# A change to a kernel

A Trainium2 kernel in Tile. Each change is traced through the code before it is run; then its result is given, and at the end why.

## The inputs

The reference program's inputs, by name, type and shape:

~~~text
L0_attn_src: float32 [4, 1024, 128]
L0_attn_ln1_g: float32 [128]
L0_attn_ln1_b: float32 [128]
L0_attn_ln2_g: float32 [128]
L0_attn_ln2_b: float32 [128]
L0_attn_W1: float32 [128, 512]
L0_attn_b1: float32 [512]
L0_attn_W2: float32 [512, 128]
L0_attn_b2: float32 [128]
L0_ffn_gate_w: float32 [8, 128]
L0_ffn_w1: float32 [8, 512, 128]
L0_ffn_b1: float32 [8, 512]
L0_ffn_w2: float32 [8, 128, 512]
L0_ffn_b2: float32 [8, 128]
L0_ffn_sw1: float32 [512, 128]
L0_ffn_sb1: float32 [512]
L0_ffn_sw2: float32 [128, 512]
L0_ffn_sb2: float32 [128]
L0_c: float32 [4, 128]
L0_wmod: float32 [128, 768]
~~~

## The kernel

This version passes the check below. Lines that stand in the diff are not repeated here, as marked.

~~~python
from contextlib import ExitStack
import concourse.bass as bass
import concourse.tile as tile
from concourse import mybir
from concourse._compat import with_exitstack
from concourse.masks import make_identity
F32 = mybir.dt.float32
BF16 = mybir.dt.bfloat16
AF = mybir.ActivationFunctionType
ALU = mybir.AluOpType
AX = mybir.AxisListType
P = 128
D = 128
B, S = 4, 1024
H, DH = 16, 8
W = 32
QT_N = 64
F = 512
NF = F // P
E = 8
BT = 4
TPB = S // P
NT = B * TPB
NBLK = NT // BT
EPS = 1e-5
MASKED = -1e9
@with_exitstack
def adaln_layer(
    ctx: ExitStack,
    tc: tile.TileContext,
    x,
    ln1_g,
    ln1_b,
    ln2_g,
    ln2_b,
    ffw1,
    ffb1,
    ffw2,
    ffb2,
    gate_t,
    w1_t,
    b1_t,
    w2_t,
    b2,
    c_t,
    wmod,
    out,
):
    nc = tc.nc
    cp = ctx.enter_context(tc.tile_pool(name="const", bufs=1))
    def const(name, shape, dtype=F32):
        return cp.tile(shape, dtype, tag=name, name=name)
    xr = const("xr", [P, NT, D])
    x_v = x.rearrange("b (t p) d -> b p t d", p=P)
    out_v = out.rearrange("b (t p) d -> b p t d", p=P)
    def load_x(b):
        nc.sync.dma_start(xr[:, b * TPB : (b + 1) * TPB, :], x_v[b])
    ct = const("ct", [P, B])
    nc.sync.dma_start(ct, c_t)
    wm = const("wm", [P, 6 * D])
    nc.sync.dma_start(wm, wmod)
    load_x(0)
    vecs = {}
    for name, src in (("g1", ln1_g), ("b1", ln1_b), ("g2", ln2_g), ("b2", ln2_b)):
        vecs[name] = const(f"ln_{name}", [P, D])
        nc.sync.dma_start(vecs[name], src.partition_broadcast(P))
    f1 = const("f1", [P, F])
    nc.sync.dma_start(f1, ffw1)
    f2 = const("f2", [P, NF, D])
    nc.sync.dma_start(f2, ffw2.rearrange("(c p) d -> p c d", p=P))
    fb1 = const("fb1", [P, NF])
    nc.sync.dma_start(fb1, ffb1)
    fb2 = const("fb2", [P, D])
    nc.sync.dma_start(fb2, ffb2.partition_broadcast(P))
    gate = const("gate", [P, E])
    nc.sync.dma_start(gate, gate_t)
    for b in range(1, B):
        load_x(b)
    b1e = const("b1e", [P, E + 1, NF])
    nc.sync.dma_start(b1e, b1_t)
    b2e = const("b2e", [E + 1, D])
    nc.sync.dma_start(b2e, b2)
    w1e = const("w1e", [P, E + 1, F])
    w2e = const("w2e", [P, E + 1, NF, D])
    for e in (E, *range(E)):
        nc.sync.dma_start(w1e[:, e, :], w1_t[e])
        nc.sync.dma_start(w2e[:, e, :, :], w2_t[e].rearrange("(c p) d -> p c d", p=P))
# ... lines 88 to 102 stand in the diff
        nc.gpsimd.memset(ml, 0.0)
        for qi, d in enumerate(starts):
            for sign in (1, -1):
                nc.gpsimd.affine_select(
                    out=ml[:, qi, :], in_=ml[:, qi, :], pattern=[[-sign, QT_N]],
# ... lines 108 to 146 stand in the diff
            nc.vector.bn_aggr(mv[:, t, :], st[:, t, :])
        nc.gpsimd.tensor_scalar(rs, mv[:, :, 1], EPS, None, ALU.add)
        nc.gpsimd.tensor_tensor(rs, rs, nhalf, ALU.pow)
        for t in range(BT):
# ... lines 151 to 465 stand in the diff
                nc.tensor.matmul(
                    py[:, t, :], lhsT=hg[:, c, cols], rhs=w2e[:, e, c, :],
                    start=c == 0, stop=c == NF - 1 and not shared,
                )
            if shared:
                nc.tensor.matmul(py[:, t, :], lhsT=wt[:, cols], rhs=b2e, start=False, stop=True)
        if shared:
            nc.vector.tensor_copy(acc, py)
            return
        for t in range(BT):
            nc.vector.scalar_tensor_tensor(
                acc[:, t, :], py[:, t, :], we[:, m * BT + t, e : e + 1], acc[:, t, :],
                ALU.mult, ALU.add,
            )
        if e == E - 1:
            b, half = divmod(m, TPB // BT)
            xs = xr[:, m * BT : (m + 1) * BT, :]
# ... lines 483 to 496 stand in the diff
    from concourse.bass_utils import run_bass_kernel_spmd
    a = {k: np.asarray(v) for k, v in inputs.items()}
    attn = lambda k: a["L0_attn_" + k]
    ffn = lambda k: a["L0_ffn_" + k]
    rows = lambda v: v.reshape(-1, NF, P).transpose(2, 0, 1)
    given = {
        "x": attn("src"),
        "ln1_g": attn("ln1_g"),
        "ln1_b": attn("ln1_b"),
        "ln2_g": attn("ln2_g"),
        "ln2_b": attn("ln2_b"),
        "ffw1": attn("W1"),
        "ffb1": attn("b1").reshape(NF, P).T,
        "ffw2": attn("W2"),
        "ffb2": attn("b2"),
        "gate_t": ffn("gate_w").T,
        "w1_t": np.concatenate([ffn("w1"), ffn("sw1")[None]]).transpose(0, 2, 1),
        "b1_t": rows(np.concatenate([ffn("b1"), ffn("sb1")[None]])),
        "w2_t": np.concatenate([ffn("w2"), ffn("sw2")[None]]).transpose(0, 2, 1),
        "b2": np.concatenate([ffn("b2"), ffn("sb2")[None]]),
        "c_t": a["L0_c"].T,
        "wmod": a["L0_wmod"],
    }
    nc = bacc.Bacc("TRN2", target_bir_lowering=False, num_devices=1)
    arrays, args = {}, []
    for name, v in given.items():
        v = np.ascontiguousarray(v)
        arrays[f"in_{name}"] = v
        args.append(
            nc.dram_tensor(f"in_{name}", v.shape, mybir.dt.from_np(v.dtype), kind="ExternalInput").ap()
        )
    args.append(nc.dram_tensor("out_0", (B, S, D), F32, kind="ExternalOutput").ap())
    with tile.TileContext(nc) as tc:
        adaln_layer(tc, *args)
    r = run_bass_kernel_spmd(nc, [arrays], core_ids=[0])
    return r.results[0]["out_0"]
~~~

## The check

Each version is built for the chip and then run in the instruction-level simulator with its race detector on. The run must end, and the outputs must be finite and agree with the reference within bounds. A version can fail by a data race, a semaphore race, a deadlock, NaN or inf, wrong values, a read of memory that it has not written, or a refusal by the build. The simulator fills memory that was never written with NaN and refuses most reads of bytes that still belong to an earlier tile. Tile gives a tile its slot at its first write; tiles of one tag take their slots in the order in which the code first writes them, while other ready work may be reordered; a deadlock over slots is found when the kernel is built. The race detector takes semaphore waits and drains, with what follows from them, as order. Queue order serves between TensorE's matmuls and transposes, except in the row-tile case below; on another engine it does not order a compute instruction's write after an earlier compute instruction's read, whatever the distance. It also counts as data races, when nothing orders them, two engines on one PSUM bank and 32-partition quadrant, reads included; two matmuls from different row tiles of one tiling mode into one bank and quadrant; and two Pool instructions in which different Q7 cores both read or both write the same 16 partitions, the cores being counted from each operand's start partition. A wait on an engine's compute instruction covers its earlier compute instructions. Most reads of SBUF or PSUM bytes last written under another tensor's name are refused, padding included.

## Change 1, to the kernel above

~~~diff
--- before.py
+++ after.py
@@ -88,15 +88,14 @@
     ident = const("ident", [P, P])
     make_identity(nc, ident)
     identb = const("identb", [P, P], BF16)
-    nc.vector.tensor_copy(identb, ident)
+    nc.scalar.copy(identb, ident)
     nhalf = const("nhalf", [P, BT])
     nc.gpsimd.memset(nhalf, -0.5)
-    tri = const("tri", [P, E, E])
-    nc.gpsimd.memset(tri, 1.0)
-    nc.gpsimd.affine_select(
-        out=tri, in_=tri, pattern=[[1, E], [-1, E]], compare_op=ALU.is_gt,
-        fill=0.0, base=0, channel_multiplier=0,
-    )
+    v9s = [const(f"v9{i}", [P, TPB, H, DH + 1]) for i in range(2)]
+    for v9 in v9s:
+        nc.gpsimd.memset(v9[:, :, :, DH : DH + 1], 1.0)
+    we = const("we", [P, NT, E + 1])
+    nc.gpsimd.memset(we[:, :, E : E + 1], 1.0)
     masks = []
     for v, starts in enumerate(((0, -W), (-W, -W), (-W, -2 * W))):
         ml = const(f"maskl{v}", [P, 2, QT_N], BF16)
@@ -108,39 +107,63 @@
                     compare_op=ALU.is_ge, fill=MASKED, base=W + sign * d, channel_multiplier=sign,
                 )
         masks.append(ml)
-    shifts = []
-    for v, d in enumerate((0, -W, -2 * W)):
-        sh = const(f"shift{v}", [QT_N + 3 * H, H, P], BF16)
-        nc.gpsimd.memset(sh, 1.0)
-        parts = sh[QT_N : QT_N + 3 * H, :, :]
-        nc.gpsimd.memset(parts, 0.0)
-        for part in range(3):
-            nc.gpsimd.affine_select(
-                out=parts, in_=parts, pattern=[[-1, H], [0, P]], compare_op=ALU.not_equal,
-                fill=1.0, base=-H * part, channel_multiplier=1,
-            )
-        rows = sh[0:QT_N, :, :]
-        nc.gpsimd.memset(rows, 0.0)
-        for sign in (1, -1):
-            nc.gpsimd.affine_select(
-                out=rows, in_=rows, pattern=[[0, H], [sign, P]], compare_op=ALU.is_ge,
-                fill=MASKED, base=W + sign * d, channel_multiplier=-sign,
-            )
-        shifts.append(sh)
     blk = const("blk", [P, 4])
     nc.vector.tensor_reduce(
         blk, ident.rearrange("p (g j d) -> p j g d", j=4, d=DH), AX.XY, ALU.max
     )
+    RQ = QT_N + 3 * H
+    seed = const("seed", [RQ, 3, P], BF16)
+    nc.gpsimd.memset(seed, 0.0)
+    for part in range(3):
+        nc.gpsimd.affine_select(
+            out=seed[QT_N:RQ, 0, 0:H], in_=seed[QT_N:RQ, 0, 0:H], pattern=[[-1, H]],
+            compare_op=ALU.not_equal, fill=1.0, base=-H * part, channel_multiplier=1,
+        )
+    shifts = []
+    for v, d in enumerate((0, -W, -2 * W)):
+        rows = seed[0:QT_N, v, :]
+        for sign in (1, -1):
+            nc.gpsimd.affine_select(
+                out=rows, in_=rows, pattern=[[sign, P]], compare_op=ALU.is_ge,
+                fill=MASKED, base=W + sign * d, channel_multiplier=-sign,
+            )
+        sh = const(f"shift{v}", [RQ, H, P], BF16)
+        nc.scalar.copy(sh[0:QT_N, :, :], rows.unsqueeze(1).to_broadcast([QT_N, H, P]))
+        nc.scalar.copy(
+            sh[QT_N:RQ, :, :], seed[QT_N:RQ, 0, 0:H].unsqueeze(2).to_broadcast([3 * H, H, P])
+        )
+        shifts.append(sh)
+    tri = const("tri", [P, E, E])
+    nc.gpsimd.memset(tri, 1.0)
+    nc.gpsimd.affine_select(
+        out=tri, in_=tri, pattern=[[1, E], [-1, E]], compare_op=ALU.is_gt,
+        fill=0.0, base=0, channel_multiplier=0,
+    )
+    npads = []
+    for i in range(2):
+        pad = const(f"npad{i}", [P, RQ], BF16)
+        for q in range(2):
+            rows = slice(q * QT_N, (q + 1) * QT_N)
+            nc.vector.tensor_copy(pad[rows, 0:QT_N], identb[rows, rows])
+        npads.append(pad)
     gball = const("gball", [P, B, D])
     h2t = const("h2t", [P, NT * P])
-    we = const("we", [P, NT, E + 1])
-    nc.gpsimd.memset(we, 1.0)
     def bcast(v, n=BT):
         return v.unsqueeze(1).to_broadcast([P, n, D])
-    def normalise(pool, dst, src, tag):
-        st = pool.tile([P, BT, 6], F32, tag="st", name=f"st_{tag}")
-        mv = pool.tile([P, BT, 2], F32, tag="mv", name=f"mv_{tag}")
-        rs = pool.tile([P, BT], F32, tag="rs", name=f"rs_{tag}")
+    one = ctx.enter_context(tc.tile_pool(name="one", bufs=1))
+    two = ctx.enter_context(tc.tile_pool(name="two", bufs=2))
+    small = ctx.enter_context(tc.tile_pool(name="small", bufs=3))
+    psb = ctx.enter_context(tc.tile_pool(name="psb", bufs=3, space=bass.MemoryType.PSUM))
+    pss = ctx.enter_context(tc.tile_pool(name="pss", bufs=1, space=bass.MemoryType.PSUM))
+    shared_bank = ctx.enter_context(tc.tile_pool(name="psq", bufs=1, space=bass.MemoryType.PSUM)).tile(
+        [P, 512], F32, tag="shared", name="shared_bank"
+    )
+    def bank(name, shape=None):
+        return pss.tile(shape or [P, 512], F32, tag="bank", name=name)
+    def normalise(dst, src, tag):
+        st = small.tile([P, BT, 6], F32, tag="st", name=f"st_{tag}")
+        mv = small.tile([P, BT, 2], F32, tag="mv", name=f"mv_{tag}")
+        rs = small.tile([P, BT], F32, tag="rs", name=f"rs_{tag}")
         for t in range(BT):
             nc.vector.bn_stats(st[:, t, :], src[:, t, :])
         for t in range(BT):
@@ -151,315 +174,300 @@
             nc.vector.tensor_scalar(
                 dst[:, t, :], src[:, t, :], mv[:, t, 0:1], rs[:, t : t + 1], ALU.subtract, ALU.mult
             )
-    with ExitStack() as ph:
-        one = ph.enter_context(tc.tile_pool(name="one", bufs=1))
-        two = ph.enter_context(tc.tile_pool(name="two", bufs=2))
-        small = ph.enter_context(tc.tile_pool(name="small", bufs=4))
-        psb = ph.enter_context(tc.tile_pool(name="psb", bufs=3, space=bass.MemoryType.PSUM))
-        pss = ph.enter_context(tc.tile_pool(name="pss", bufs=2, space=bass.MemoryType.PSUM))
-        def bank(name):
-            return pss.tile([P, 512], F32, tag="bank", name=name)
-        v9s, npads = [], []
-        for i in range(2):
-            v9 = one.tile([P, TPB, H, DH + 1], F32, tag=f"v9{i}", name=f"v9{i}")
-            nc.gpsimd.memset(v9, 1.0)
-            v9s.append(v9)
-            pad = one.tile([P, QT_N + 3 * H], BF16, tag=f"npad{i}", name=f"npad{i}")
-            for q in range(2):
-                rows = slice(q * QT_N, (q + 1) * QT_N)
-                nc.vector.tensor_copy(pad[rows, 0:QT_N], identb[rows, rows])
-            npads.append(pad)
-        sc = one.tile([P, B], F32, tag="sc", name="sc")
-        nc.scalar.activation(sc, ct, AF.Silu)
-        batches = {}
-        blocks = {}
-        kept = {}
-        def prep_batch(b):
-            cb = two.tile([P, P], F32, tag="cb", name=f"cb{b}", bufs=1)
-            nc.vector.tensor_copy(cb, sc[:, b : b + 1].to_broadcast([P, P]))
-            mod = two.tile([P, 6, D], F32, tag="mod", name=f"mod{b}")
-            for half in range(2):
-                pm = bank(f"pm{b}_{half}")
-                cols = slice(half * 3 * D, (half + 1) * 3 * D)
-                nc.tensor.matmul(pm[:, : 3 * D], lhsT=cb, rhs=wm[:, cols], start=True, stop=True)
-                nc.vector.tensor_copy(
-                    mod[:, 3 * half : 3 * half + 3, :].rearrange("p a d -> p (a d)"), pm[:, : 3 * D]
-                )
-            for a in (1, 4):
-                nc.vector.tensor_scalar(mod[:, a, :], mod[:, a, :], 1.0, None, ALU.add)
-            for a, dst in ((2, mod[:, 2, :]), (5, gball[:, b, :])):
-                g = mod[:, a, :]
-                pos = two.tile([P, D], F32, tag="pos", name=f"pos{b}_{a}", bufs=1)
-                neg = two.tile([P, D], F32, tag="neg", name=f"neg{b}_{a}", bufs=1)
+    sc = const("sc", [P, B])
+    nc.scalar.activation(sc, ct, AF.Silu)
+    batches = {}
+    heads = {}
+    def modulation(b):
+        cb = one.tile([P, P], F32, tag="pos", name=f"cb{b}")
+        nc.vector.tensor_copy(cb, sc[:, b : b + 1].to_broadcast([P, P]))
+        mod = two.tile([P, 2, 2, D], F32, tag="mod", name=f"mod{b}", bufs=3)
+        gates = one.tile([P, 2, D], F32, tag="gates", name=f"gates{b}")
+        ag = two.tile([P, 2, D], F32, tag="ag", name=f"ag{b}", bufs=3)
+        batches[b] = mod, ag
+        def product(half):
+            pm = bank(f"pm{b}_{half}")
+            cols = slice(half * 3 * D, (half + 1) * 3 * D)
+            nc.tensor.matmul(pm[:, : 3 * D], lhsT=cb, rhs=wm[:, cols], start=True, stop=True)
+            nc.vector.tensor_copy(mod[:, half, 0, :], pm[:, 0:D])
+            nc.vector.tensor_scalar(mod[:, half, 1, :], pm[:, D : 2 * D], 1.0, None, ALU.add)
+            nc.vector.tensor_copy(gates[:, half, :], pm[:, 2 * D : 3 * D])
+        def bound():
+            for a, dst in ((0, gates[:, 0, :]), (1, gball[:, b, :])):
+                g = gates[:, a, :]
+                pos = one.tile([P, D], F32, tag="pos", name=f"pos{b}_{a}")
+                neg = one.tile([P, D], F32, tag="neg", name=f"neg{b}_{a}")
                 nc.vector.tensor_scalar(pos, g, 0.0, None, ALU.is_ge)
                 nc.vector.tensor_scalar(neg, g, 0.0, None, ALU.is_lt)
                 nc.vector.scalar_tensor_tensor(pos, g, 0.25, pos, ALU.max, ALU.mult)
                 nc.vector.scalar_tensor_tensor(neg, g, -0.25, neg, ALU.min, ALU.mult)
                 nc.vector.tensor_tensor(dst, pos, neg, ALU.add)
-            ag = two.tile([P, 2, D], F32, tag="ag", name=f"ag{b}")
-            nc.vector.tensor_tensor(ag[:, 0, :], mod[:, 2, :], vecs["g2"], ALU.mult)
-            nc.vector.tensor_tensor(ag[:, 1, :], mod[:, 2, :], vecs["b2"], ALU.mult)
-            kt = two.tile([P, S], F32, tag="kt", name=f"kt{b}")
-            ks = two.tile([P, 4, S], F32, tag="ks", name=f"ks{b}")
-            win = two.tile([P, 2 * TPB - 2, H, DH + 1], F32, tag="win", name=f"win{b}")
-            batches[b] = (mod, ag, kt, ks, win)
-        def prep_block(b, half):
-            mod, _, kt, ks, win = batches[b]
-            v9 = v9s[b % 2]
-            t0 = half * BT
-            xs = xr[:, b * TPB + t0 : b * TPB + t0 + BT, :]
-            n4 = one.tile([P, BT, D], F32, tag="n4", name=f"n4_{b}_{half}")
-            normalise(small, n4, xs, f"a{b}_{half}")
-            nc.gpsimd.tensor_tensor(n4, n4, bcast(mod[:, 1, :]), ALU.mult)
-            nc.vector.tensor_tensor(n4, n4, bcast(mod[:, 0, :]), ALU.add)
-            nc.gpsimd.tensor_copy(
-                v9[:, t0 : t0 + BT, :, 0:DH], n4.rearrange("p t (h d) -> p t h d", d=DH)
-            )
-            pk = bank(f"pk{b}_{half}")
-            for t in range(BT):
-                nc.tensor.transpose(pk[:, t * P : (t + 1) * P], n4[:, t, :], ident)
-            cols = slice(t0 * P, (t0 + BT) * P)
-            nc.scalar.copy(kt[:, cols], pk)
-            for j in range(4):
+            nc.vector.tensor_tensor(ag[:, 0, :], gates[:, 0, :], vecs["g2"], ALU.mult)
+            nc.vector.tensor_tensor(ag[:, 1, :], gates[:, 0, :], vecs["b2"], ALU.mult)
+        return product, bound
+    def embed(b, half):
+        mod, _ = batches[b]
+        v9 = v9s[b % 2]
+        t0 = half * BT
+        n4 = one.tile([P, BT, D], F32, tag="n4", name=f"n4_{b}_{half}")
+        normalise(n4, xr[:, b * TPB + t0 : b * TPB + t0 + BT, :], f"a{b}_{half}")
+        nc.gpsimd.tensor_tensor(n4, n4, bcast(mod[:, 0, 1, :]), ALU.mult)
+        nc.vector.tensor_tensor(n4, n4, bcast(mod[:, 0, 0, :]), ALU.add)
+        nc.gpsimd.tensor_copy(
+            v9[:, t0 : t0 + BT, :, 0:DH], n4.rearrange("p t (h d) -> p t h d", d=DH)
+        )
+        return n4
+    def keys(b, half, n4):
+        if half == 0:
+            heads[b] = (
+                two.tile([P, S], F32, tag="kt", name=f"kt{b}"),
+                two.tile([P, 4, S], F32, tag="ks", name=f"ks{b}"),
+                two.tile([P, 2 * TPB - 2, H, DH + 1], F32, tag="win", name=f"win{b}"),
+            )
+        kt, ks, win = heads[b]
+        pk = bank(f"pk{b}_{half}")
+        for t in range(BT):
+            nc.tensor.transpose(pk[:, t * P : (t + 1) * P], n4[:, t, :], ident)
+        cols = slice(half * BT * P, (half + 1) * BT * P)
+        nc.scalar.copy(kt[:, cols], pk)
+        for j in range(4):
+            if j < 2:
                 nc.vector.tensor_scalar(
                     ks[:, j, cols], kt[:, cols], blk[:, j : j + 1], None, ALU.mult
                 )
-            if half:
-                wins = win.rearrange("p (t i) h d -> p i t (h d)", i=2)
-                vf = v9.rearrange("p t h d -> p t (h d)")
-                n = TPB - 1
-                nc.sync.dma_start(wins[0 : P - W, 0, :, :], vf[W:P, 0:n, :])
-                nc.sync.dma_start(wins[P - W : P, 0, :, :], vf[0:W, 1:TPB, :])
-                nc.sync.dma_start(wins[0:W, 1, :, :], vf[P - W : P, 0:n, :])
-                nc.sync.dma_start(wins[W:P, 1, :, :], vf[0 : P - W, 1:TPB, :])
-        def window(t, qi):
-            return min(max(t * P + qi * QT_N - W, 0), S - P)
-        def variant(t):
-            return 0 if t == 0 else 2 if t == TPB - 1 else 1
-        def scores(i):
-            b, t = divmod(i, TPB)
-            _, _, kt, ks, _ = batches[b]
-            npad = npads[t % 2]
-            nm = small.tile([P, H], F32, tag="nm", name=f"nm{i}")
-            for gp in range(2):
-                ps = psb.tile([P, 2, 4, P], F32, tag="big", name=f"s_{i}_{gp}")
-                for g2 in range(2):
+            else:
+                nc.scalar.activation(ks[:, j, cols], kt[:, cols], AF.Copy, scale=blk[:, j : j + 1])
+        if half:
+            wins = win.rearrange("p (t i) h d -> p i t (h d)", i=2)
+            vf = v9s[b % 2].rearrange("p t h d -> p t (h d)")
+            n = TPB - 1
+            nc.sync.dma_start(wins[0 : P - W, 0, :, :], vf[W:P, 0:n, :])
+            nc.sync.dma_start(wins[P - W : P, 0, :, :], vf[0:W, 1:TPB, :])
+            nc.sync.dma_start(wins[0:W, 1, :, :], vf[P - W : P, 0:n, :])
+            nc.sync.dma_start(wins[W:P, 1, :, :], vf[0 : P - W, 1:TPB, :])
+    def window(t, qi):
+        return min(max(t * P + qi * QT_N - W, 0), S - P)
+    def variant(t):
+        return 0 if t == 0 else 2 if t == TPB - 1 else 1
+    nms, nqs, exps, pos = {}, {}, {}, {}
+    def scores(i, gp):
+        b, t = divmod(i, TPB)
+        kt, ks, _ = heads[b]
+        if gp == 0:
+            nms[i] = small.tile([P, H], F32, tag="nm", name=f"nm{i}")
+        nm = nms[i]
+        ps = psb.tile([P, 2, 4, P], F32, tag="big", name=f"s_{i}_{gp}")
+        for g2 in range(2):
+            nc.tensor.matmul(
+                ps[:, g2, :, :],
+                lhsT=masks[variant(t)].rearrange("p a q -> p (a q)"),
+                rhs=identb.unsqueeze(1).to_broadcast([P, 4, P]),
+                start=True, stop=False, skip_group_check=True,
+            )
+        for qi in range(2):
+            for g2 in range(2):
+                rows = slice(32 * (2 * gp + g2), 32 * (2 * gp + g2 + 1))
+                q0, k0 = t * P + qi * QT_N, window(t, qi)
+                nc.tensor.matmul(
+                    ps[qi * QT_N : (qi + 1) * QT_N, g2, :, :],
+                    lhsT=kt[rows, q0 : q0 + QT_N], rhs=ks[rows, :, k0 : k0 + P],
+                    start=False, stop=True, skip_group_check=True,
+                )
+        nc.vector.tensor_reduce(
+            nm[:, 8 * gp : 8 * gp + 8].rearrange("p (g j) -> p g j", g=2),
+            ps, AX.X, ALU.max, negate=True,
+        )
+        if gp == 0:
+            return
+        parts = npads[i % 2][:, QT_N:RQ].rearrange("p (s h) -> p s h", s=3)
+        rest = small.tile([P, H], F32, tag="rest", name=f"rest{i}")
+        nc.gpsimd.tensor_copy(parts[:, 0, :], nm)
+        nc.gpsimd.tensor_tensor(rest, nm, parts[:, 0, :], ALU.subtract)
+        nc.gpsimd.tensor_copy(parts[:, 1, :], rest)
+        nc.gpsimd.tensor_tensor(parts[:, 2, :], rest, parts[:, 1, :], ALU.subtract)
+    def maxima(i):
+        pq = shared_bank[0:RQ, 320 + 64 * (i % 2) : 384 + 64 * (i % 2)].bitcast(BF16)
+        nc.tensor.transpose(pq, npads[i % 2], identb)
+        nqs[i] = two.tile([RQ, P], BF16, tag="nq", name=f"nq{i}")
+        nc.scalar.copy(nqs[i], pq)
+    def exponentials(i, gp):
+        b, t = divmod(i, TPB)
+        kt, ks, _ = heads[b]
+        nq = nqs[i]
+        ps = psb.tile([P, 2, 4, 2, QT_N], F32, tag="big", name=f"st_{i}_{gp}")
+        for g2 in range(2):
+            for j in range(4):
+                h = 4 * (2 * gp + g2) + j
+                if variant(t) == 1:
                     nc.tensor.matmul(
-                        ps[:, g2, :, :],
-                        lhsT=masks[variant(t)].rearrange("p a q -> p (a q)"),
-                        rhs=identb.unsqueeze(1).to_broadcast([P, 4, P]),
-                        start=True, stop=False, skip_group_check=True,
+                        ps[:, g2, j, :, :].rearrange("p a q -> p (a q)"),
+                        lhsT=shifts[1][:, h, :], rhs=nq,
+                        start=j == 0, stop=False, skip_group_check=True,
                     )
+                    continue
                 for qi in range(2):
-                    for g2 in range(2):
-                        rows = slice(32 * (2 * gp + g2), 32 * (2 * gp + g2 + 1))
-                        q0, k0 = t * P + qi * QT_N, window(t, qi)
-                        nc.tensor.matmul(
-                            ps[qi * QT_N : (qi + 1) * QT_N, g2, :, :],
-                            lhsT=kt[rows, q0 : q0 + QT_N], rhs=ks[rows, :, k0 : k0 + P],
-                            start=False, stop=True, skip_group_check=True,
-                        )
-                nc.vector.tensor_reduce(
-                    nm[:, 8 * gp : 8 * gp + 8].rearrange("p (g j) -> p g j", g=2),
-                    ps, AX.X, ALU.max, negate=True,
+                    which = (t * P + qi * QT_N - window(t, qi)) // W
+                    nc.tensor.matmul(
+                        ps[:, g2, j, qi, :],
+                        lhsT=shifts[which][:, h, :], rhs=nq[:, qi * QT_N : (qi + 1) * QT_N],
+                        start=j == 0 and qi == 0, stop=False, skip_group_check=True,
+                    )
+        for qi in range(2):
+            for g2 in range(2):
+                rows = slice(32 * (2 * gp + g2), 32 * (2 * gp + g2 + 1))
+                q0, k0 = t * P + qi * QT_N, window(t, qi)
+                nc.tensor.matmul(
+                    ps[:, g2, :, qi, :],
+                    lhsT=kt[rows, k0 : k0 + P], rhs=ks[rows, :, q0 : q0 + QT_N],
+                    start=False, stop=True, skip_group_check=True,
                 )
-            parts = npad[:, QT_N : QT_N + 3 * H].rearrange("p (s h) -> p s h", s=3)
-            rest = small.tile([P, H], F32, tag="rest", name=f"rest{i}")
-            nc.gpsimd.tensor_copy(parts[:, 0, :], nm)
-            nc.gpsimd.tensor_tensor(rest, nm, parts[:, 0, :], ALU.subtract)
-            nc.gpsimd.tensor_copy(parts[:, 1, :], rest)
-            nc.gpsimd.tensor_tensor(parts[:, 2, :], rest, parts[:, 1, :], ALU.subtract)
-            pq = pss.tile([QT_N + 3 * H, P], BF16, tag="bank", name=f"pq{i}")
-            nc.tensor.transpose(pq, npad, identb)
-            nq = two.tile([QT_N + 3 * H, P], BF16, tag="nq", name=f"nq{i}")
-            nc.scalar.copy(nq, pq)
-            return nq
-        def attend(i, nq):
-            b, t = divmod(i, TPB)
-            _, _, kt, ks, win = batches[b]
-            v9 = v9s[b % 2]
-            if i % BT == 0:
-                blocks[i // BT] = two.tile([P, BT, D], F32, tag="y", name=f"y{i // BT}")
-            y = blocks[i // BT][:, i % BT, :].rearrange("p (h d) -> p h d", d=DH)
-            exps = []
-            for gp in range(2):
-                ps = psb.tile([P, 2, 4, 2, QT_N], F32, tag="big", name=f"st_{i}_{gp}")
-                for g2 in range(2):
-                    for j in range(4):
-                        h = 4 * (2 * gp + g2) + j
-                        if variant(t) == 1:
-                            nc.tensor.matmul(
-                                ps[:, g2, j, :, :].rearrange("p a q -> p (a q)"),
-                                lhsT=shifts[1][:, h, :], rhs=nq,
-                                start=j == 0, stop=False, skip_group_check=True,
-                            )
-                            continue
-                        for qi in range(2):
-                            which = (t * P + qi * QT_N - window(t, qi)) // W
-                            nc.tensor.matmul(
-                                ps[:, g2, j, qi, :],
-                                lhsT=shifts[which][:, h, :], rhs=nq[:, qi * QT_N : (qi + 1) * QT_N],
-                                start=j == 0 and qi == 0, stop=False, skip_group_check=True,
-                            )
-                for qi in range(2):
-                    for g2 in range(2):
-                        rows = slice(32 * (2 * gp + g2), 32 * (2 * gp + g2 + 1))
-                        q0, k0 = t * P + qi * QT_N, window(t, qi)
-                        nc.tensor.matmul(
-                            ps[:, g2, :, qi, :],
-                            lhsT=kt[rows, k0 : k0 + P], rhs=ks[rows, :, q0 : q0 + QT_N],
-                            start=False, stop=True, skip_group_check=True,
-                        )
-                ex = two.tile([P, 2, 4, 2, QT_N], F32, tag="ex", name=f"ex_{i}_{gp}", bufs=3)
-                nc.scalar.activation(ex, ps, AF.Exp)
-                exps.append(ex)
-            po = bank(f"po{i}")
-            o = po[:, : H * (DH + 1)].rearrange("p (h d) -> p h d", d=DH + 1)
-            for gp in range(2):
-                for g2 in range(2):
-                    for j in range(4):
-                        h = 4 * (2 * gp + g2) + j
-                        for qi in range(2):
-                            w = 2 * t + qi
-                            edge = w == 0 or w == 2 * TPB - 1
-                            v = v9[:, t, h, :] if edge else win[:, w - 1, h, :]
-                            nc.tensor.matmul(
-                                o[qi * QT_N : (qi + 1) * QT_N, h, :],
-                                lhsT=exps[gp][:, g2, j, qi, :], rhs=v,
-                                start=True, stop=True, skip_group_check=True,
-                            )
-            rd = small.tile([P, H], F32, tag="rd", name=f"rd{i}")
-            nc.vector.reciprocal(rd, o[:, :, DH])
-            nc.vector.tensor_tensor(
-                y, o[:, :, 0:DH], rd.unsqueeze(2).to_broadcast([P, H, DH]), ALU.mult
-            )
-            nc.gpsimd.tensor_tensor(y, y, v9[:, t, :, 0:DH], ALU.add)
-        def transposed(dst, src, name):
-            pt = bank(name)
-            for t in range(BT):
-                nc.tensor.transpose(pt[:, t * P : (t + 1) * P], src[:, t, :], ident)
-            nc.scalar.copy(dst, pt)
-        def post(m, stage):
-            b = m * BT // TPB
-            mod, ag, _, _, _ = batches[b]
-            xs = xr[:, m * BT : (m + 1) * BT, :]
-            if stage == 0:
-                y = blocks.pop(m)
-                x1 = two.tile([P, BT, D], F32, tag="x1", name=f"x1_{m}")
-                normalise(small, x1, y, f"b{m}")
-                nc.gpsimd.tensor_tensor(x1, x1, bcast(vecs["g1"]), ALU.mult)
-                nc.vector.tensor_tensor(x1, x1, bcast(vecs["b1"]), ALU.add)
-                x1t = one.tile([P, BT * P], F32, tag="x1t", name=f"x1t_{m}")
-                transposed(x1t, x1, f"px1_{m}")
-                nc.gpsimd.tensor_tensor(x1, x1, bcast(fb2), ALU.add)
-                nc.gpsimd.tensor_tensor(xs, xs, bcast(ag[:, 1, :]), ALU.add)
-                kept[m] = x1, x1t
-            elif stage == 1:
-                x1, x1t = kept[m]
-                hf = one.tile([P, NF, BT * P], F32, tag="hf", name=f"hf_{m}")
-                for c in range(NF):
-                    pf = bank(f"pf{m}_{c}")
-                    nc.tensor.matmul(
-                        pf, lhsT=f1[:, c * P : (c + 1) * P], rhs=x1t, start=True, stop=True
-                    )
-                    nc.scalar.activation(hf[:, c, :], pf, AF.Relu, bias=fb1[:, c : c + 1])
-                kept[m] = x1, hf
-            elif stage == 2:
-                x1, hf = kept[m]
-                pf = bank(f"pg{m}")
-                for t in range(BT):
-                    cols = slice(t * P, (t + 1) * P)
-                    for c in range(NF):
-                        nc.tensor.matmul(
-                            pf[:, cols], lhsT=hf[:, c, cols], rhs=f2[:, c, :],
-                            start=c == 0, stop=c == NF - 1,
-                        )
-                nc.vector.tensor_tensor(x1, x1, pf.rearrange("p (t d) -> p t d", d=D), ALU.add)
-                normalise(small, x1, x1, f"c{m}")
-                nc.gpsimd.tensor_tensor(x1, x1, bcast(ag[:, 0, :]), ALU.mult)
-                nc.vector.tensor_tensor(xs, xs, x1, ALU.add)
-                kept[m] = x1, None
-            else:
-                x1, _ = kept.pop(m)
-                normalise(small, x1, xs, f"d{m}")
-                nc.gpsimd.tensor_tensor(x1, x1, bcast(mod[:, 4, :]), ALU.mult)
-                nc.vector.tensor_tensor(x1, x1, bcast(mod[:, 3, :]), ALU.add)
-                ht = h2t[:, m * BT * P : (m + 1) * BT * P]
-                transposed(ht, x1, f"ph{m}")
-                pl = bank(f"pl{m}")
-                lg = pl[:, : BT * E].rearrange("p (t e) -> p t e", e=E)
-                for t in range(BT):
-                    nc.tensor.matmul(
-                        lg[:, t, :], lhsT=ht[:, t * P : (t + 1) * P], rhs=gate, start=True, stop=True
-                    )
-                route(m, lg)
-        def route(m, lg):
-            mx = small.tile([P, BT], F32, tag="mx", name=f"mx{m}")
-            nc.vector.tensor_reduce(mx, lg, AX.X, ALU.max, negate=True)
-            pr = small.tile([P, BT, E], F32, tag="pr", name=f"pr{m}")
-            nc.vector.tensor_tensor(pr, lg, mx.unsqueeze(2).to_broadcast([P, BT, E]), ALU.add)
-            nc.scalar.activation(pr, pr, AF.Exp)
-            sm = small.tile([P, BT], F32, tag="sm", name=f"sm{m}")
-            nc.vector.tensor_reduce(sm, pr, AX.X, ALU.add)
-            nc.vector.reciprocal(sm, sm)
-            nc.vector.tensor_tensor(pr, pr, sm.unsqueeze(2).to_broadcast([P, BT, E]), ALU.mult)
-            four = [P, BT, E, E]
-            other, own = pr.unsqueeze(2).to_broadcast(four), pr.unsqueeze(3).to_broadcast(four)
-            gt = small.tile(four, F32, tag="gt", name=f"gt{m}", bufs=1)
-            eq = small.tile(four, F32, tag="eq", name=f"eq{m}", bufs=1)
-            nc.vector.tensor_tensor(gt, other, own, ALU.is_gt)
-            nc.vector.tensor_tensor(eq, other, own, ALU.is_equal)
-            nc.vector.tensor_tensor(eq, eq, tri.unsqueeze(1).to_broadcast(four), ALU.mult)
-            nc.vector.tensor_tensor(gt, gt, eq, ALU.add)
-            rk = small.tile([P, BT, E], F32, tag="rk", name=f"rk{m}")
-            nc.vector.tensor_reduce(rk, gt, AX.X, ALU.add)
-            nc.vector.scalar_tensor_tensor(
-                we[:, m * BT : (m + 1) * BT, 0:E], rk, 2.0, pr, ALU.is_lt, ALU.mult
-            )
-        prep_batch(0)
-        prep_block(0, 0)
-        prep_block(0, 1)
-        nq = None
-        for i in range(NT + BT + 1):
-            b, t = divmod(i, TPB)
-            after = scores(i) if i < NT else None
-            if 0 < i <= NT:
-                attend(i - 1, nq)
-            nq = after
-            if i > BT:
-                post((i - 1) // BT - 1, (i - 1) % BT)
-            if b + 1 < B:
-                if t == BT:
-                    prep_batch(b + 1)
-                if t in (BT, BT + 1):
-                    prep_block(b + 1, t - BT)
-    hp = ctx.enter_context(tc.tile_pool(name="hp", bufs=2))
-    ap = ctx.enter_context(tc.tile_pool(name="ap", bufs=2))
-    psh = ctx.enter_context(tc.tile_pool(name="psh", bufs=4, space=bass.MemoryType.PSUM))
-    psy = ctx.enter_context(tc.tile_pool(name="psy", bufs=3, space=bass.MemoryType.PSUM))
-    psw = ctx.enter_context(tc.tile_pool(name="psw", bufs=1, space=bass.MemoryType.PSUM))
+        ex = two.tile([P, 2, 4, 2, QT_N], F32, tag="ex", name=f"ex_{i}_{gp}", bufs=3)
+        nc.scalar.activation(ex, ps, AF.Exp)
+        exps[i, gp] = ex
+    blocks = {}
+    def values(i, quarter):
+        b, t = divmod(i, TPB)
+        _, _, win = heads[b]
+        v9 = v9s[b % 2]
+        if quarter == 0:
+            pos[i] = shared_bank[:, 160 * (i % 2) : 160 * (i % 2) + H * (DH + 1)].rearrange(
+                "p (h d) -> p h d", d=DH + 1
+            )
+        o = pos[i]
+        gp, g2 = divmod(quarter, 2)
+        for j in range(4):
+            h = 4 * quarter + j
+            for qi in range(2):
+                w = 2 * t + qi
+                edge = w == 0 or w == 2 * TPB - 1
+                v = v9[:, t, h, :] if edge else win[:, w - 1, h, :]
+                nc.tensor.matmul(
+                    o[qi * QT_N : (qi + 1) * QT_N, h, :],
+                    lhsT=exps[i, gp][:, g2, j, qi, :], rhs=v,
+                    start=True, stop=True, skip_group_check=True,
+                )
+        if quarter < 3:
+            return
+        if i % BT == 0:
+            blocks[i // BT] = two.tile([P, BT, D], F32, tag="y", name=f"y{i // BT}")
+        y = blocks[i // BT][:, i % BT, :].rearrange("p (h d) -> p h d", d=DH)
+        rd = small.tile([P, H], F32, tag="rd", name=f"rd{i}")
+        nc.vector.reciprocal(rd, o[:, :, DH])
+        nc.vector.tensor_tensor(y, o[:, :, 0:DH], rd.unsqueeze(2).to_broadcast([P, H, DH]), ALU.mult)
+        nc.gpsimd.tensor_tensor(y, y, v9[:, t, :, 0:DH], ALU.add)
+    kept = {}
+    def transposed(dst, src, name):
+        pt = bank(name)
+        for t in range(BT):
+            nc.tensor.transpose(pt[:, t * P : (t + 1) * P], src[:, t, :], ident)
+        nc.scalar.copy(dst, pt)
+    def residual(m):
+        return (xr[:, m * BT : (m + 1) * BT, :], *batches[m * BT // TPB])
+    def first_norm(m):
+        y = blocks.pop(m)
+        x1 = two.tile([P, BT, D], F32, tag="x1", name=f"x1_{m}")
+        normalise(x1, y, f"b{m}")
+        nc.gpsimd.tensor_tensor(x1, x1, bcast(vecs["g1"]), ALU.mult)
+        nc.vector.tensor_tensor(x1, x1, bcast(vecs["b1"]), ALU.add)
+        kept[m] = (x1,)
+    def turn(m):
+        (x1,) = kept[m]
+        xs, _, ag = residual(m)
+        x1t = one.tile([P, BT * P], F32, tag="x1t", name=f"x1t_{m}")
+        transposed(x1t, x1, f"px1_{m}")
+        nc.gpsimd.tensor_tensor(x1, x1, bcast(fb2), ALU.add)
+        nc.gpsimd.tensor_tensor(xs, xs, bcast(ag[:, 1, :]), ALU.add)
+        hf = one.tile([P, NF, BT * P], F32, tag="hf", name=f"hf_{m}")
+        kept[m] = x1, x1t, hf
+    def widen(m, c, parts=(0, 1)):
+        x1, x1t, hf = kept[m]
+        if parts[0] == 0:
+            kept[m, c] = bank(f"pf{m}_{c}")
+        pf = kept[m, c]
+        for part in parts:
+            cols = slice(part * 2 * P, (part + 1) * 2 * P)
+            nc.tensor.matmul(
+                pf[:, cols], lhsT=f1[:, c * P : (c + 1) * P], rhs=x1t[:, cols], start=True, stop=True
+            )
+        if parts[-1] == 1:
+            nc.scalar.activation(hf[:, c, :], pf, AF.Relu, bias=fb1[:, c : c + 1])
+    def narrow(m, t):
+        x1, _, hf = kept[m]
+        pg = bank(f"pg{m}_{t}", [P, D])
+        for c in range(NF):
+            nc.tensor.matmul(
+                pg, lhsT=hf[:, c, t * P : (t + 1) * P], rhs=f2[:, c, :],
+                start=c == 0, stop=c == NF - 1,
+            )
+        nc.vector.tensor_tensor(x1[:, t, :], x1[:, t, :], pg, ALU.add)
+    def later_norms(m):
+        x1, _, _ = kept.pop(m)
+        xs, mod, ag = residual(m)
+        normalise(x1, x1, f"c{m}")
+        nc.gpsimd.tensor_tensor(x1, x1, bcast(ag[:, 0, :]), ALU.mult)
+        nc.vector.tensor_tensor(xs, xs, x1, ALU.add)
+        normalise(x1, xs, f"d{m}")
+        nc.gpsimd.tensor_tensor(x1, x1, bcast(mod[:, 1, 1, :]), ALU.mult)
+        nc.vector.tensor_tensor(x1, x1, bcast(mod[:, 1, 0, :]), ALU.add)
+        kept[m] = x1
+    def turn_again(m):
+        transposed(h2t[:, m * BT * P : (m + 1) * BT * P], kept.pop(m), f"ph{m}")
+    def route(m):
+        lg = shared_bank[:, 448 : 448 + BT * E].rearrange("p (t e) -> p t e", e=E)
+        for t in range(BT):
+            cols = slice((m * BT + t) * P, (m * BT + t + 1) * P)
+            nc.tensor.matmul(lg[:, t, :], lhsT=h2t[:, cols], rhs=gate, start=True, stop=True)
+        mx = small.tile([P, BT], F32, tag="mx", name=f"mx{m}")
+        nc.vector.tensor_reduce(mx, lg, AX.X, ALU.max, negate=True)
+        pr = small.tile([P, BT, E], F32, tag="pr", name=f"pr{m}")
+        nc.vector.tensor_tensor(pr, lg, mx.unsqueeze(2).to_broadcast([P, BT, E]), ALU.add)
+        nc.scalar.activation(pr, pr, AF.Exp)
+        sm = small.tile([P, BT], F32, tag="sm", name=f"sm{m}")
+        nc.vector.tensor_reduce(sm, pr, AX.X, ALU.add)
+        nc.vector.reciprocal(sm, sm)
+        nc.vector.tensor_tensor(pr, pr, sm.unsqueeze(2).to_broadcast([P, BT, E]), ALU.mult)
+        four = [P, BT, E, E]
+        other, own = pr.unsqueeze(2).to_broadcast(four), pr.unsqueeze(3).to_broadcast(four)
+        gt = small.tile(four, BF16, tag="gt", name=f"gt{m}", bufs=1)
+        eq = small.tile(four, BF16, tag="eq", name=f"eq{m}", bufs=1)
+        nc.vector.tensor_tensor(gt, other, own, ALU.is_gt)
+        nc.vector.tensor_tensor(eq, other, own, ALU.is_equal)
+        nc.vector.tensor_tensor(eq, eq, tri.unsqueeze(1).to_broadcast(four), ALU.mult)
+        nc.vector.tensor_tensor(gt, gt, eq, ALU.add)
+        rk = small.tile([P, BT, E], F32, tag="rk", name=f"rk{m}")
+        nc.vector.tensor_reduce(rk, gt, AX.X, ALU.add)
+        nc.vector.scalar_tensor_tensor(
+            we[:, m * BT : (m + 1) * BT, 0:E], rk, 2.0, pr, ALU.is_lt, ALU.mult
+        )
+    accs = {}
+    pair = []
     def up(m, e):
-        hg = hp.tile([P, NF, BT * P], F32, tag="hg", name=f"hg{m}_{e}", bufs=3)
+        if len(pair) % 2 == 0:
+            pair.append(two.tile([P, 2, NF, BT * P], F32, tag="ks", name=f"hg{m}_{e}"))
+            hg = pair[-1][:, 0, :, :]
+        else:
+            hg = pair.pop()[:, 1, :, :]
+        ph = None
         for c in range(NF):
-            ph = psh.tile([P, BT * P], F32, tag="ph", name=f"ph{m}_{e}_{c}")
+            if c % 2 == 0:
+                ph = psb.tile([P, 2, BT * P], F32, tag="big", name=f"ph{m}_{e}_{c}")
             nc.tensor.matmul(
-                ph, lhsT=w1e[:, e, c * P : (c + 1) * P], rhs=h2t[:, m * BT * P : (m + 1) * BT * P],
-                start=True, stop=True,
-            )
-            nc.scalar.activation(hg[:, c, :], ph, AF.Gelu, bias=b1e[:, e, c : c + 1])
+                ph[:, c % 2, :], lhsT=w1e[:, e, c * P : (c + 1) * P],
+                rhs=h2t[:, m * BT * P : (m + 1) * BT * P], start=True, stop=True,
+            )
+            nc.scalar.activation(hg[:, c, :], ph[:, c % 2, :], AF.Gelu, bias=b1e[:, e, c : c + 1])
         return hg
-    accs = {}
     def down(m, e, hg):
         shared = e == E
         if shared:
-            pw = psw.tile([E + 1, BT * P], F32, tag="pw", name=f"pw{m}")
+            pw = bank(f"pw{m}", [E + 1, BT * P])
             for t in range(BT):
                 nc.tensor.transpose(pw[:, t * P : (t + 1) * P], we[:, m * BT + t, :], ident)
-            wt = ap.tile([E + 1, BT * P], F32, tag="wt", name=f"wt{m}")
+            wt = two.tile([E + 1, BT * P], F32, tag="kt", name=f"wt{m}")
             nc.vector.tensor_copy(wt, pw)
-            accs[m] = ap.tile([P, BT, D], F32, tag="acc", name=f"acc{m}")
+            accs[m] = two.tile([P, BT, D], F32, tag="y", name=f"acc{m}")
         acc = accs[m]
-        py = psy.tile([P, BT, D], F32, tag="py", name=f"py{m}_{e}")
+        py = bank(f"py{m}_{e}", [P, BT, D])
         for t in range(BT):
             cols = slice(t * P, (t + 1) * P)
             for c in range(NF):
@@ -483,14 +491,98 @@
             nc.vector.tensor_tensor(acc, acc, bcast(gball[:, b, :]), ALU.mult)
             nc.gpsimd.tensor_tensor(xs, xs, acc, ALU.add)
             nc.sync.dma_start(out_v[b][:, half * BT : (half + 1) * BT, :], xs)
-    before = None
+    def experts():
+        before = None
+        for m in range(NBLK):
+            for e in (E, *range(E)):
+                hg = up(m, e)
+                yield
+                if before is not None:
+                    down(*before)
+                    yield
+                before = m, e, hg
+        down(*before)
+    places = {}
+    def at(i, place, f, *args):
+        places.setdefault((i, place), []).append(lambda: f(*args))
+    embedded = {}
+    def embed_at(b, half):
+        embedded[half] = embed(b, half)
+    def keys_at(b, half):
+        keys(b, half, embedded.pop(half))
+    mods = {}
+    def modulation_at(b):
+        mods[b] = modulation(b)
+        mods[b][0](0)
+    for b in range(1, B):
+        i = (b - 1) * TPB
+        at(i + 1, "b", modulation_at, b)
+        at(i + 1, "d", lambda b=b: (mods[b][0](1), mods[b][1]()))
+        at(i + 3, "b", embed_at, b, 0)
+        at(i + 5, "c", keys_at, b, 0)
+        at(i + 5, "d", embed_at, b, 1)
+        at(i + 6, "d", keys_at, b, 1)
     for m in range(NBLK):
-        for e in (E, *range(E)):
-            hg = up(m, e)
-            if before is not None:
-                down(*before)
-            before = m, e, hg
-    down(*before)
+        q = m * BT
+        at(q + 6, "e", first_norm, m)
+        at(q + 8, "a", turn, m)
+        at(q + 8, "c", widen, m, 0)
+        at(q + 8, "d", widen, m, 1, (0,))
+        at(q + 9, "a", widen, m, 1, (1,))
+        at(q + 9, "b", widen, m, 2, (0,))
+        at(q + 9, "c", widen, m, 2, (1,))
+        at(q + 9, "d", widen, m, 3, (0,))
+        at(q + 10, "a", widen, m, 3, (1,))
+        at(q + 10, "b", narrow, m, 0)
+        at(q + 10, "d", narrow, m, 1)
+        at(q + 11, "a", narrow, m, 2)
+        at(q + 11, "c", narrow, m, 3)
+        at(q + 11, "e", later_norms, m)
+        at(q + 14, "c", turn_again, m)
+        at(q + 15, "d", route, m)
+    with tc.manual_schedule(engines={mybir.EngineType.PE}):
+        product, bound = modulation(0)
+        first = embed(0, 0)
+        product(0)
+        keys(0, 0, first)
+        product(1)
+        second = embed(0, 1)
+        keys(0, 1, second)
+        bound()
+        work = experts()
+        last = max(i for i, _ in places)
+        for i in range(last + 1):
+            def go(place):
+                for f in places.get((i, place), ()):
+                    f()
+                if i > NT + 2:
+                    next(work)
+            if i < NT:
+                scores(i, 0)
+            go("a")
+            if 0 <= i - 3 < NT:
+                values(i - 3, 0)
+            if 0 <= i - 2 < NT:
+                exponentials(i - 2, 0)
+            go("b")
+            if 0 <= i - 1 < NT:
+                maxima(i - 1)
+            if 0 <= i - 3 < NT:
+                values(i - 3, 1)
+            if i < NT:
+                scores(i, 1)
+            go("c")
+            if 0 <= i - 3 < NT:
+                values(i - 3, 2)
+            if 0 <= i - 2 < NT:
+                exponentials(i - 2, 1)
+            go("d")
+            if 0 <= i - 3 < NT:
+                values(i - 3, 3)
+            for f in places.get((i, "e"), ()):
+                f()
+        for _ in work:
+            pass
 def kernel(**inputs):
     import concourse.bacc as bacc
     import numpy as np
~~~

### Trace

1. The hunks, in order.
 - Constants: `identb` is now copied by ScalarE. `v9s`, `we` and `npads` become constants. `seed` [112, 3, 128] BF16 feeds `shifts` through ScalarE broadcast copies. `tri` moves.
 - Pools: `one`, `two`, `small` (3 bufs), `psb` (3), `pss` (1, tag `bank`, formerly 2) and a permanent `shared_bank`. The separate expert pools go.
 - - Body: split into `modulation`, `embed`, `keys`, `scores`, `maxima`, `exponentials`, `values`, `first_norm`, `turn`, `widen`, `narrow`, `later_norms`, `turn_again` and `route`. `values`, `maxima` and `route` use slices of `shared_bank`.
 - Experts: `hg` borrows tag `ks`, `ph` borrows `big`, `wt` borrows `kt`, `acc` borrows `y`; `pw` and `py` use `bank`.
 - Driver: a `places` table keyed (i, place), run under `tc.manual_schedule(engines={mybir.EngineType.PE})`.

2. Constants. Is every read byte written? `seed` is memset whole, then `affine_select` sets 0:64 for each v and 64:112 in slice 0, columns 0:16. The two copies into `sh` cover partitions 0:64 and 64:112, which is all 112. `we[:, :, E]` is memset, and `route` writes 0:E before `down` transposes it. `v9` column 8 is memset, and 0:8 is written by `embed`. `npads` columns 0:64 are written for both halves of the partitions, and 64:112 by `scores` before `maxima`. All are covered.

3. SBUF space, bytes per partition, small tiles rounded up to 32.
 - Constants: loaded tensors 63,696; `ident`, `identb`, `nhalf` 784; `v9s` 9,216; `we` 1,152; masks 768; `blk` 16; `seed` 768; shifts 12,288; `tri` 256; npads 448; `gball` 2,048; `h2t` 16,384; `sc` 16. That is 107,840, or 107,936 with rounding.
 - `one`: 512 + 512 + 1,024 + 2,048 + 2,048 + 8,192 = 14,336.
 - `two`: mod 6,144, ag 3,072, kt 8,192, ks 32,768, win 16,128, nq 512, ex 12,288, y 4,096, x1 4,096 = 87,296.
 - `small`: 672 × 3 + 1,024 = 3,040.
 - Total 212,608 against 208 KiB = 212,992. It fits by 384 bytes, as far as the approximate limit in the Trainium skill (SBUF) tells.

4. PSUM space. `big` is 2·4·128·4 = 4,096 bytes, two banks; three bufs make 6. `bank` is 1 and `shared_bank` is 1, so 8 of 8 are used.

5. `shared_bank`. Output slots are 0:144 and 160:304, `pq` takes 320:384 and 384:448, logits take 448:480. Nothing overlaps. Can one `start=True` damage another group? The Trainium skill (PSUM) says the first-matmul flag clears bits over the bank, not data. Every matmul here is a single start-and-stop product, so no partial sum is lost. Engine pairs on this bank belong to one tile, so same-bank accesses by two engines are serialised. Contraction is over 128 rows throughout, so there are no differing row tiles. `bitcast(BF16)` turns 64 words into 128 elements, matching the transpose. This closes.

6. `scores` and `exponentials`. The K=32 products with different `g2` go to `ps[:, g2]`, and each g2 slice is 2,048 bytes, one bank. Products with the same `g2` and different `qi` share one row tile. Row tiles do not mix within a bank except after the full-height seed, whose rows overlap them. Nothing is found here.

7. Borrowed tags. `next(work)` runs only for `i > NT + 2`, so from i = 35. The last `exponentials` is at i − 2 = 31, i = 33, and the last `values` at i = 34. So `ks` has no later attention reader when `hg` takes slots. Each `ks` tile holds two `hg`; with the `before` delay two pairs are enough.

8. Tag `bank`, one slot, with the PE order pinned. A tile left open across places must see no other `bank` tile first written before it closes. The split ones come from `widen`: `parts=(0,)` creates `kept[m, c] = bank(...)` and writes half; `parts=(1,)` writes the other half, and only then does `nc.scalar.activation(hg[...], pf, AF.Relu...)` read it. Open spans, with q = 4m:
 - c=1: (q+8,"d") to (q+9,"a");
 - c=2: (q+9,"b") to (q+9,"c");
 - c=3: (q+9,"d") to (q+10,"a").

9. Other `bank` users: `turn` (q+8,"a"), the unsplit `widen` c=0 (q+8,"c"), `narrow` (q+10 "b","d"; q+11 "a","c"), `turn_again` (q+14,"c"), `product` (1, 9, 17 at "b" and "d"), `keys` (5, 13, 21 at "c"; 6, 14, 22 at "d"). Does one fall inside a span? First trip, m = 0, i = 9: (9,"b") holds `modulation_at(2)` and then `widen(0, 2, (0,))`. The batch loop registers first, so `pm` is written and drained before `pf0_2` opens. (9,"d") is likewise safe: `product(1)` precedes `widen(0, 3, (0,))`.

10. Middle trip, m = 1, q = 4, i = 13.
 - (13,"b"): `widen(1, 2, (0,))` opens `pf1_2`, and its first matmul takes the only slot.
 - (13,"c"): b = 2 gives `i = 8`, so `at(i + 5, "c", keys_at, b, 0)` lands here. So does `at(q + 9, "c", widen, m, 2, (1,))`.
 - `places.setdefault(...).append` keeps registration order, and the `for b` loop runs before the `for m` loop. `go("c")` therefore calls `keys(2, 0, ...)` first, then `widen(1, 2, (1,))`.

11. In `keys`, `pk = bank(f"pk{b}_{half}")` is first written by `nc.tensor.transpose(pk[:, ...], ...)`. That write needs the slot of `pf1_2`. Its release depends on all its accessors, including the second-half matmul and the Relu. That matmul is emitted after the transposes, on PE, whose order `manual_schedule` holds to the code's order by its name and argument. So the transposes wait for the release, the release waits for the matmul, and the matmul stands behind the transposes. Could another slot serve? `pss` has `bufs=1`. Could the matmul be hoisted? Not with PE's order pinned. The cycle stands.

12. Remaining places. The same clash recurs at i = 21 (b = 3, m = 3). At i = 5 no `widen` exists yet, and at i = 14 "d" `keys` precedes `narrow(1, 1)` with nothing open. `pw` in `down` is copied out before `py` is written.

13. Weighing. Space fits narrowly, and the shared-bank accesses are ordered. The one-slot cycle at (13,"c") is met on every schedule that keeps PE in code order, while the kernel is being built, so before any simulation. The only doubt is what `manual_schedule` does exactly, which is not printed. The forecast is a deadlock over the `bank` slot, found at build.

Verdict before the run: it deadlocks (chance of passing: 6 in 100).

### Result

The version deadlocked.

~~~text
DeadlockException: Deadlock detected!
Tile n4_2_1_1797 (needed by I-1811, InstTensorScalarPtr from kernel.py::174) is waiting for a slot of tag 'n4' of pool 'one' (bufs=1); all of that tag's slots are held by n4_2_0_1467.
Tile pk2_0_1762 (needed by I-1763, InstMatmult from kernel.py::230) is waiting for a slot of tag 'bank' of pool 'pss' (bufs=1); all of that tag's slots are held by pf1_2_1733.
If the tiles on a line above must be live at the same time, raise bufs= for their tag or give some of them another tag.
  line 621, in kernel: with tile.TileContext(nc) as tc:
~~~

## Trying a fix

Steps 10 and 11 found this: the message's pk2_0 is blocked on tag bank (bufs=1) by pf1_2, and n4_2_1 waits behind n4_2_0, which those unfinished transposes still read. The repair runs `keys_at` before pf1_2 opens, at place "b", where the b loop registers first.

~~~diff
--- before.py
+++ after.py
@@ -520,5 +520,5 @@
         at(i + 1, "d", lambda b=b: (mods[b][0](1), mods[b][1]()))
         at(i + 3, "b", embed_at, b, 0)
-        at(i + 5, "c", keys_at, b, 0)
+        at(i + 5, "b", keys_at, b, 0)
         at(i + 5, "d", embed_at, b, 1)
         at(i + 6, "d", keys_at, b, 1)
~~~

At i = 13 and 21, pf1_1 and pf3_1 close at "a"; `keys` then takes and drains the bank before `widen` opens c=2 at "b". `embed` for half 0 stands two trips earlier and for half 1 at "d", so n4 stays single. From i = 35, `down` falls at "a" and "c", after each closing `widen`. No tile or space is added. A hidden race or value error remains the risk. Chance of passing: 85 in 100.

The patched version read memory that it had not written, or went out of bounds.

~~~text
RuntimeError: Attempt to read data for sbuf tensor mod0_242 (id: 43) accessed memory that's uninitialized
~~~

### A second try, on top of the first

The build now ends, so the slot fault named first is gone; a second fault it hid shows. The message names only mod0: memory read before it is written. In the driver, `first = embed(0, 0)` stands before `product(0)`. `embed` multiplies n4 by `mod[:, 0, 1, :]` and adds `mod[:, 0, 0, :]`, while both slices are written only inside `product(0)`. Tile takes dependencies from program order, so those reads wait for no write, and the later write waits for them. The change brought this in: the old code filled mod in `prep_batch(0)` before `prep_block(0, 0)`. The repair has to put `product(0)` first. Later batches already do, `modulation_at` at i + 1 against `embed_at` at i + 3; `bound` and `later_norms` follow both products.

~~~diff
--- before.py
+++ after.py
@@ -543,6 +543,6 @@
     with tc.manual_schedule(engines={mybir.EngineType.PE}):
         product, bound = modulation(0)
+        product(0)
         first = embed(0, 0)
-        product(0)
         keys(0, 0, first)
         product(1)
~~~

Both slices of mod0 are written before `embed(0, 0)` reads them. The order on PE is unchanged, `product(0)` and then the transposes of `keys(0, 0, first)`, so pm0_0 still gives up the bank before pk0_0, and no tile is added. Reads of kt, ks, win, hf, npads and `we` each follow their writes when recounted. A race in the shared bank or a wrong value could still show, which this run did not reach. Chance of passing: 85 in 100.

The patched version passed the check.

The run confirms both repairs for the check, not on a chip, where the patched version was not run. The second run got past the build with the `keys_at` edit alone; the `product(0)` edit was run only on top of it. The patch cures both faults. It keeps the change, but half 0's `keys` now comes one place earlier. By the code, `at(i + 5, "d", keys_at, b, 0)`, ahead of `embed_at`, would serve too; this was not run.

## Why change 1 failed

A one-slot tag allows one unfinished tile: whatever finishes it must not wait, through data or through a pinned engine order, for another tile's first write to the same tag. Before the change `pss` had two slots, each `bank` tile was filled and read within one call, and PE was not pinned.

The second fault falls under Tile's tracking of dependencies through the access history: a read traced ahead of every write of its bytes gets no wait, so the producer must come first in the code.

On a chip. The build stops while the instructions are being ordered, so no program exists and nothing reaches a chip.

The trace in hindsight. The forecast was right. Steps 10 and 11 decided it. Step 12's repeat at i = 21 is correct by the code, not shown by the failing run, and gone in the patched version. Step 6's "full-height seed" is false for `exponentials`, where the seed has `RQ` = 112 rows. Step 9's list leaves out `down`'s `pw` and `py`; while the places run, `down` falls only at "a" and "c", after that place's callbacks, where no split `pf` of block 7 is open, so no clash follows.

Missed altogether: `first = embed(0, 0)` before `product(0)`, which the second run exposed. Step 1 is wrong that `we` becomes a constant: it was one already, and the change moves it and narrows its memset to column `E`. The SBUF sum recounts to 212,608. The doubt in step 13 about `manual_schedule` is settled as far as this cycle goes.

To carry over. When a change cuts a tag to one slot, splits a tile's writes over several schedule places and pins PE order, list per place which callbacks run and in what registration order, and check that none opens that tag while a split tile is open. Check also that a tile filled by a returned closure is written before its first reader is called.
